# A change to a kernel

A Trainium2 kernel in Tile for eight cores. Each change is traced through the code before it is run; then its result is given, and at the end why.

## The inputs

From the reference program:

~~~python
kernel_name = 'mk_seq_postln_d1_jaxref_r8_f0c93c'
~~~

The reference program's inputs, by name, type and shape, before any split over the cores:

~~~text
L0_attn_x: bfloat16 [8, 512, 256]
L0_attn_Wq: bfloat16 [16, 256, 16]
L0_attn_bq: bfloat16 [16, 16]
L0_attn_Wk: bfloat16 [16, 256, 16]
L0_attn_bk: bfloat16 [16, 16]
L0_attn_Wv: bfloat16 [16, 256, 16]
L0_attn_bv: bfloat16 [16, 16]
L0_attn_Wo: bfloat16 [256, 256]
L0_attn_bo: bfloat16 [256]
L0_ffn_gate_w: bfloat16 [256, 768]
L0_ffn_up_w: bfloat16 [256, 768]
L0_ffn_down_w: bfloat16 [768, 256]
L0_ffn_gate_scale: bfloat16 [768]
L0_ffn_up_scale: bfloat16 [768]
L0_ffn_down_scale: bfloat16 [256]
~~~

## The kernel

This version passes the check below.

~~~python
from concourse import mybir
import concourse.bass as bass
from concourse.masks import make_identity
F32 = mybir.dt.float32
BF = mybir.dt.bfloat16
I32 = mybir.dt.int32
U16 = mybir.dt.uint16
ALU = mybir.AluOpType
ACT = mybir.ActivationFunctionType
ALL = ("core_a", "core_b", "hbm")
EPS = 1e-5
NW = 576
def input_shard_spec():
    return {
        "L0_attn_x": (ALL, None, None),
        "L0_ffn_gate_w": ("hbm", ("core_a", "core_b")),
        "L0_ffn_up_w": ("hbm", ("core_a", "core_b")),
        "L0_ffn_down_w": (None, ALL),
        "L0_ffn_gate_scale": (("core_a", "core_b"),),
        "L0_ffn_up_scale": (("core_a", "core_b"),),
        "L0_ffn_down_scale": (ALL,),
    }
def kernel(tc, ins, outs):
    nc = tc.nc
    with (
        tc.sbuf_pool(name="const", bufs=1) as cp,
        tc.sbuf_pool(name="work", bufs=2) as wp,
        tc.sbuf_pool(name="probs", bufs=4) as pp,
        tc.psum_pool(name="ps_s", bufs=3) as ps_s,
        tc.psum_pool(name="ps_o", bufs=1) as ps_o,
        tc.psum_pool(name="ps_g", bufs=1) as ps_g,
        tc.manual_schedule(),
    ):
        body(tc, nc, ins, outs[0], cp, wp, pp, ps_s, ps_o, ps_g)
def body(tc, nc, ins, out, cp, wp, pp, ps_s, ps_o, ps_g):
    group = [list(range(8))]
    def slot(name):
        return ps_s.tile([128, 2, 512], F32, name=name, tag="s")
    xs = cp.tile([128, 4, 256], BF, name="xs")
    nc.sync.dma_start(out=xs[:], in_=ins["L0_attn_x"][0].rearrange("(b p) c -> p b c", p=128))
    wq, wk, wv = (cp.tile([128, 16, 2, 16], BF, name="w" + n) for n in "qkv")
    for t, n, e in ((wq, "q", nc.scalar), (wk, "k", nc.sync), (wv, "v", nc.scalar)):
        e.dma_start(out=t[:], in_=ins["L0_attn_W" + n].rearrange("h (p j) d -> p h j d", j=2))
    bqk = cp.tile([128, 2, 2], BF, name="bqk")
    for i, n in enumerate("qk"):
        nc.gpsimd.dma_start(
            out=bqk[:, i, :], in_=ins["L0_attn_b" + n].rearrange("(m h) d -> (h d) m", m=2)
        )
    mine = cp.tile([128, NW], BF, name="mine")
    nc.sync.dma_start(out=mine[:, 0:192], in_=ins["L0_ffn_gate_w"][:, :])
    nc.sync.dma_start(out=mine[:, 192:384], in_=ins["L0_ffn_up_w"][:, :])
    dw = ins["L0_ffn_down_w"].rearrange("(q r) o -> r q o", r=192)
    dm = mine[:, 384:576].rearrange("p (k o) -> p k o", k=6)
    nc.sync.dma_start(out=dm[:, 0:4, :], in_=dw[0:128])
    for e in range(2):
        nc.sync.dma_start(out=dm[64 * e : 64 * e + 64, 4:6, :], in_=dw[128:192, e::2, :])
    scl = cp.tile([128, NW], BF, name="scl")
    for n, lo, rep, w in (("gate", 0, 1, 192), ("up", 192, 1, 192), ("down", 384, 6, 32)):
        s = ins[f"L0_ffn_{n}_scale"]
        nc.sync.dma_start(
            out=scl[:, lo : lo + rep * w].rearrange("p (c i) -> p c i", c=rep),
            in_=s[:].unsqueeze(0).unsqueeze(0).broadcast_to([128, rep, w]),
        )
    wo = cp.tile([128, 2, 256], BF, name="wo")
    nc.sync.dma_start(out=wo[:], in_=ins["L0_attn_Wo"].rearrange("(k p) o -> p k o", p=128))
    bvo = cp.tile([128, 2, 256], BF, name="bvo")
    nc.gpsimd.dma_start(
        out=bvo[:, 0, :],
        in_=ins["L0_attn_bv"].rearrange("h d -> (h d)").unsqueeze(0).broadcast_to([128, 256]),
    )
    nc.gpsimd.dma_start(out=bvo[:, 1, :], in_=ins["L0_attn_bo"][:].unsqueeze(0).broadcast_to([128, 256]))
    junk = cp.tile([128, 256], BF, name="junk")
    nc.vector.memset(junk[:], 1.0)
    nhalf = cp.tile([128, 1], F32, name="nhalf")
    nc.vector.memset(nhalf[:], -0.5)
    vx = cp.tile([128, 4, 16, 17], BF, name="vx")
    nc.vector.memset(vx[:, :, :, 16:17], 1.0)
    ident = cp.tile([128, 128], BF, name="ident")
    make_identity(nc, ident[:])
    pidx = cp.tile([128, 1], I32, name="pidx")
    nc.gpsimd.iota(pidx[:], [[0, 1]], base=0, channel_multiplier=1)
    pbit = cp.tile([128, 1], I32, name="pbit")
    nc.vector.tensor_single_scalar(pbit[:], pidx[:], 16, ALU.bitwise_and)
    hmask = cp.tile([128, 2], F32, name="hmask")
    nc.vector.tensor_scalar(hmask[:, 0:1], pbit[:], -1.0 / 16, 1.0, ALU.mult, ALU.add)
    nc.vector.tensor_scalar(hmask[:, 1:2], pbit[:], 1.0 / 16, None, ALU.mult)
    def warm(n):
        w = ps_o.tile([128, 256], F32, name="warm", tag="o")
        for _ in range(n):
            nc.tensor.matmul(w[:], lhsT=junk[:, 0:128], rhs=junk[:], start=True, stop=True)
    warm(12)
    xT = cp.tile([128, 2, 512], BF, name="xT")
    tp = ps_g.tile([128, 2, 4, 128], BF, name="tpx", tag="g")
    for j in range(2):
        for b in range(4):
            nc.tensor.transpose(tp[:, j, b, :], xs[:, b, j::2], ident[:])
    nc.vector.tensor_copy(xT[:, 0, :], tp[:, 0].rearrange("p b t -> p (b t)"))
    nc.scalar.copy(xT[:, 1, :], tp[:, 1].rearrange("p b t -> p (b t)"))
    wqj = cp.tile([128, 2, 16, 16], BF, name="wqj")
    wkj = cp.tile([128, 2, 16, 16], BF, name="wkj")
    nc.vector.tensor_copy(wqj[:, 0], wq[:, :, 0, :])
    nc.scalar.copy(wqj[:, 1], wq[:, :, 1, :])
    warm(4)
    qT = cp.tile([128, 2, 512], BF, name="qT")
    qp = slot("qp")
    for m in range(2):
        for j in range(2):
            nc.tensor.matmul(
                qp[:, m, :], lhsT=wqj[:, j, 8 * m : 8 * m + 8, :], rhs=xT[:, j, :],
                start=(j == 0), stop=(j == 1),
            )
    nc.vector.tensor_scalar(qT[:, 0, :], qp[:, 0, :], bqk[:, 0, 0:1], None, ALU.add)
    nc.scalar.activation(qT[:, 1, :], qp[:, 1, :], ACT.Identity, bias=bqk[:, 0, 1:2])
    kT = cp.tile([128, 2, 2, 512], BF, name="kT")
    kb = cp.tile([128, 2, 2], F32, name="kb")
    nc.vector.tensor_copy(wkj[:, 0], wk[:, :, 0, :])
    nc.scalar.copy(wkj[:, 1], wk[:, :, 1, :])
    for e in range(2):
        nc.vector.tensor_scalar(kb[:, e, :], bqk[:, 1, :], hmask[:, e : e + 1], None, ALU.mult)
    def k_proj(kp, t0, n):
        for m in range(2):
            for j in range(2):
                nc.tensor.matmul(
                    kp[:, m, :], lhsT=wkj[:, j, 8 * m : 8 * m + 8, :], rhs=xT[:, j, t0 : t0 + n],
                    start=(j == 0), stop=(j == 1),
                )
    def k_evac(kp, t0, n, act=False):
        for e in range(2):
            if act and e == 1:
                for m in range(2):
                    nc.scalar.activation(
                        kT[:, e, m, t0 : t0 + n], kp[:, m, :], ACT.Identity,
                        bias=kb[:, e, m : m + 1], scale=hmask[:, e : e + 1],
                    )
            else:
                nc.vector.scalar_tensor_tensor(
                    kT[:, e, :, t0 : t0 + n], kp, hmask[:, e : e + 1],
                    kb[:, e, :].unsqueeze(2).broadcast_to([128, 2, n]), ALU.mult, ALU.add,
                )
    k01 = slot("k01")
    kv = [k01[:, b, 0:256].rearrange("p (m t) -> p m t", m=2) for b in range(2)]
    k_proj(kv[0], 0, 128)
    k_evac(kv[0], 0, 128, act=True)
    k_proj(kv[1], 128, 128)
    def v_proj(vp, b):
        for j in range(2):
            nc.tensor.matmul(
                vp, lhsT=xT[:, j, b * 128 : b * 128 + 128], rhs=wv[:, :, j, :],
                start=(j == 0), stop=(j == 1),
            )
    def v_evac(vp, b, n):
        bias = bvo[:, 0, :].rearrange("p (h d) -> p h d", d=16)
        for i in range(n):
            nc.vector.tensor_tensor(
                vx[:, b + i, :, 0:16], vp[:, i * 256 : i * 256 + 256].rearrange("p (h d) -> p h d", d=16),
                bias, ALU.add,
            )
    mag = cp.tile([128, NW], U16, name="mag")
    wr = cp.tile([128, NW], F32, name="wr")
    w8 = cp.tile([128, NW], BF, name="w8")
    wov = cp.tile([128, NW], BF, name="wov")
    wsc = cp.tile([128, NW], BF, name="wsc")
    wf = cp.tile([128, 8, NW], BF, name="wf")
    xb = cp.tile([128, 4, 256], F32, name="xb")
    def quantize():
        magf = mag[:].bitcast(BF)
        nc.vector.tensor_single_scalar(mag[:], mine[:].bitcast(U16), 0x7F80, ALU.bitwise_and)
        nc.vector.tensor_scalar(mag[:], mag[:], float(0x3C80), float(0x0A40), ALU.max, ALU.add)
        nc.gpsimd.tensor_tensor(wr[:], mine[:], magf, ALU.add)
        nc.gpsimd.tensor_tensor(w8[:], wr[:], magf, ALU.subtract)
        nc.gpsimd.tensor_scalar(wov[:], w8[:], 1.1 * 2.0**119, 0.0, ALU.mult, ALU.add)
        nc.gpsimd.tensor_tensor(wov[:], wov[:], wov[:], ALU.subtract)
        nc.gpsimd.tensor_tensor(w8[:], w8[:], wov[:], ALU.add)
        nc.gpsimd.tensor_tensor(wsc[:], w8[:], scl[:], ALU.mult)
        with tc.collective(replica_groups=group, shared_outs=[wf[:]], sems=1) as cc:
            (recv,) = cc.sems
            inc = cc.remote_dma_broadcast_einops(wf[:], wsc[:], remote_sem=recv, repeat="R p f -> S p R f")
            cc.wait_inc(recv, inc, acquire=[wf[:]])
    quantize()
    rl = cp.tile([128, 4, 16], F32, name="rl")
    pairs = []
    pairs.append((0, [[[0, 1, 8, 9], [2, 3, 10, 11]], [[4, 5, 12, 13], [6, 7, 14, 15]]]))
    for m in range(2):
        pairs.append((1, [[[8 * m + 4 * g, 8 * m + 4 * g + 1], [8 * m + 4 * g + 2, 8 * m + 4 * g + 3]]
                          for g in range(2)]))
    for tb in (2, 3):
        for m in range(2):
            for e in range(2):
                pairs.append((tb, [[[8 * m + 4 * g + e], [8 * m + 4 * g + 2 + e]] for g in range(2)]))
    def hp(tb):
        return 4 >> tb if tb < 2 else 1
    def scores(pi, which=(0, 1)):
        tb, units = pairs[pi]
        hpb, w = hp(tb), (tb + 1) * 128
        views = {}
        for k in which:
            s = slot("s")
            views[k] = s[:, :, 0 : hpb * w].rearrange("p b (h w) -> p b h w", h=hpb)
        for hi in range(hpb):
            for sb in range(tb + 1):
                for k in which:
                    for b in range(2):
                        h = units[k][b][hi]
                        m, g, e = h // 8, (h % 8) // 2, h % 2
                        nc.tensor.matmul(
                            views[k][:, b, hi, sb * 128 : sb * 128 + 128],
                            lhsT=kT[32 * g : 32 * g + 32, e, m, sb * 128 : sb * 128 + 128],
                            rhs=qT[32 * g : 32 * g + 32, m, tb * 128 : tb * 128 + 128],
                            start=True, stop=True,
                        )
        return views
    def probs(pi, view):
        tb = pairs[pi][0]
        hpb, w = hp(tb), (tb + 1) * 128
        p = pp.tile([128, 2, hpb, w], BF, name="p", tag="p")
        nc.scalar.activation(p[:], view, ACT.Exp, scale=0.25)
        diag = p[:, :, :, tb * 128 : tb * 128 + 128]
        nc.gpsimd.affine_select(
            diag, diag, [[0, 2], [0, hpb], [1, 128]], ALU.is_ge, 0.0, base=0, channel_multiplier=-1
        )
        return p
    o_of = {}
    def pv(pi, k, p):
        tb, units = pairs[pi]
        first = tb not in o_of
        if first:
            o_of[tb] = ps_o.tile([128, 16, 17], F32, name="o", tag="o")
        o = o_of[tb]
        for b in range(2):
            for hi in range(hp(tb)):
                h = units[k][b][hi]
                for sb in range(tb + 1):
                    nc.tensor.matmul(
                        o[:, h, :], lhsT=p[:, b, hi, sb * 128 : sb * 128 + 128],
                        rhs=vx[:, sb, h, :], start=first, stop=(sb == tb), skip_group_check=True,
                    )
                    first = False
    st = {}
    def norm(dst, src, res):
        r = wp.tile([128, 256], F32, name="r", bufs=3)
        nc.vector.tensor_tensor(r[:], src, res, ALU.add)
        bs = wp.tile([128, 6], F32, name="bs", bufs=4)
        nc.vector.bn_stats(bs[:], r[:])
        mv = wp.tile([128, 2], F32, name="mv", bufs=4)
        nc.vector.bn_aggr(mv[:], bs[:])
        ve = wp.tile([128, 1], F32, name="ve", bufs=4)
        nc.vector.tensor_single_scalar(ve[:], mv[:, 1:2], EPS, ALU.add)
        rs = wp.tile([128, 1], F32, name="rs", bufs=4)
        nc.gpsimd.tensor_tensor(rs[:], ve[:], nhalf[:], ALU.pow)
        nc.vector.tensor_scalar(dst, r[:], mv[:, 0:1], rs[:], ALU.subtract, ALU.mult)
    def flip(src, name):
        tp = ps_g.tile([128, 2, 128], BF, name="tp", tag="g")
        for k in range(2):
            nc.tensor.transpose(tp[:, k, :], src[:, k * 128 : k * 128 + 128], ident[:])
        t = wp.tile([128, 2, 128], BF, name=name)
        nc.vector.tensor_copy(t[:], tp[:])
        return t
    def a1(tb):
        o = o_of[tb]
        nc.vector.reciprocal(rl[:, tb, :], o[:, :, 16])
        y = wp.tile([128, 16, 16], BF, name="y")
        nc.vector.tensor_tensor(
            y[:], o[:, :, 0:16], rl[:, tb, :].unsqueeze(2).broadcast_to([128, 16, 16]), ALU.mult
        )
        st["y", tb] = y
    def a2(tb):
        yT = flip(st["y", tb][:].rearrange("p h d -> p (h d)"), "yT")
        r = ps_g.tile([128, 256], F32, name="rp", tag="g")
        for k in range(2):
            nc.tensor.matmul(r[:], lhsT=yT[:, k, :], rhs=wo[:, k, :], start=(k == 0), stop=(k == 1))
        x1 = wp.tile([128, 256], BF, name="x1", bufs=3)
        norm(x1[:], r[:], xb[:, tb, :])
        st["x1", tb] = x1
    def a4(tb):
        st["x1T", tb] = flip(st["x1", tb][:], "x1T")
        st["h", tb] = wp.tile([128, 6, 128], BF, name="h")
    def f(tb, half):
        x1T, h = st["x1T", tb], st["h", tb]
        s = slot("gu")
        for v, lo in ((0, 0), (1, 192)):
            for i in range(3):
                k = 3 * half + i
                parts = [(k, 0, 128, 0)] if k < 4 else [
                    (2 * (k - 4) + e, 128, 64, 64 * e) for e in range(2)
                ]
                for c in range(2):
                    for q, col, n, row in parts:
                        nc.tensor.matmul(
                            s[row : row + n, v, i * 128 : i * 128 + 128],
                            lhsT=wf[:, 2 * q + c, lo + col : lo + col + n], rhs=x1T[:, c, :],
                            start=(c == 0), stop=(c == 1), skip_group_check=True,
                        )
        th = wp.tile([128, 384], F32, name="th")
        nc.scalar.activation(th[:], s[:, 0, 0:384], ACT.Tanh, scale=0.5)
        sg = wp.tile([128, 384], F32, name="sg")
        nc.vector.scalar_tensor_tensor(sg[:], th[:], 1.0, s[:, 0, 0:384], ALU.add, ALU.mult)
        nc.vector.scalar_tensor_tensor(
            h[:, 3 * half : 3 * half + 3, :].rearrange("p k t -> p (k t)"), sg[:], 0.5, s[:, 1, 0:384],
            ALU.mult, ALU.mult,
        )
    def d(tb):
        h, x1 = st["h", tb], st["x1", tb]
        r2 = ps_g.tile([128, 256], F32, name="r2", tag="g")
        for k in range(6):
            nc.tensor.matmul(
                r2[:], lhsT=h[:, k, :], rhs=wf[:, :, 384 + 32 * k : 384 + 32 * k + 32],
                start=(k == 0), stop=(k == 5),
            )
        ot = wp.tile([128, 256], BF, name="ot")
        norm(ot[:], r2[:], x1[:])
        oa = wp.tile([128, 8, 256], BF, name="oa")
        with tc.collective(replica_groups=group, shared_outs=[oa[:]], sems=1) as cc:
            (recv,) = cc.sems
            inc = cc.remote_dma_broadcast_einops(oa[:], ot[:], remote_sem=recv, repeat="R p f -> S p R f")
            cc.wait_inc(recv, inc, acquire=[oa[:]])
        nc.sync.dma_start(
            out=out[:, tb * 128 : tb * 128 + 128, :].rearrange("r p c -> p r c"), in_=oa[:]
        )
    P = len(pairs)
    views = {0: scores(0)}
    k_evac(kv[1], 128, 128)
    kv23 = slot("kv23")
    k_proj(kv23[:, 0, :].rearrange("p (m t) -> p m t", m=2), 256, 256)
    for b in range(2):
        v_proj(kv23[:, 1, b * 256 : b * 256 + 256], b)
    v_evac(kv23[:, 1, :], 0, 2)
    k_evac(kv23[:, 0, :].rearrange("p (m t) -> p m t", m=2), 256, 256)
    def startup_tail():
        v23 = ps_g.tile([128, 512], F32, name="v23", tag="g")
        for b in range(2):
            v_proj(v23[:, b * 256 : b * 256 + 256], 2 + b)
        v_evac(v23[:], 2, 2)
        nc.gpsimd.tensor_tensor(
            xb[:], xs[:], bvo[:, 1, :].unsqueeze(1).broadcast_to([128, 4, 256]), ALU.add
        )
    fill = {
        0: [startup_tail],
        1: [lambda: a1(0), lambda: a2(0)],
        2: [lambda: a4(0)],
        3: [lambda: a1(1), lambda: a2(1), lambda: f(0, 0)],
        4: [lambda: a4(1), lambda: f(0, 1)],
        5: [lambda: d(0), lambda: f(1, 0)],
        6: [lambda: f(1, 1), lambda: d(1)],
        7: [lambda: a1(2), lambda: a2(2)],
        8: [lambda: a4(2), lambda: f(2, 0)],
        9: [lambda: f(2, 1)],
        10: [lambda: d(2)],
    }
    for pi in range(P):
        ps = [probs(pi, views[pi][k]) for k in range(2)]
        if pi + 1 < P:
            views[pi + 1] = scores(pi + 1)
        for k in range(2):
            pv(pi, k, ps[k])
        for fn in fill.get(pi, ()):
            fn()
    a1(3)
    a2(3)
    a4(3)
    f(3, 0)
    f(3, 1)
    d(3)
~~~

## The check

Each version is built for the chip and then run in the instruction-level simulator with its race detector on. The run must end, and the outputs must be finite and agree with the reference within bounds. A version can fail by a data race, a semaphore race, a deadlock, NaN or inf, wrong values, a read of memory that it has not written, or a refusal by the build. The simulator fills memory that was never written with NaN and refuses most reads of bytes that still belong to an earlier tile. Tile gives a tile its slot at its first write; tiles of one tag take their slots in the order in which the code first writes them, while other ready work may be reordered; a deadlock over slots is found when the kernel is built. The race detector takes semaphore waits and drains, with what follows from them, as order. Queue order serves between TensorE's matmuls and transposes, except in the row-tile case below; on another engine it does not order a compute instruction's write after an earlier compute instruction's read, whatever the distance. It also counts as data races, when nothing orders them, two engines on one PSUM bank and 32-partition quadrant, reads included; two matmuls from different row tiles of one tiling mode into one bank and quadrant; and two Pool instructions in which different Q7 cores both read or both write the same 16 partitions, the cores being counted from each operand's start partition. A wait on an engine's compute instruction covers its earlier compute instructions. Most reads of SBUF or PSUM bytes last written under another tensor's name are refused, padding included.

## Change 1, to the kernel above

~~~diff
--- before.py
+++ after.py
@@ -10,6 +10,7 @@
 ALL = ("core_a", "core_b", "hbm")
 EPS = 1e-5
 NW = 576
+OVF = 1.1 * 2.0**119
 def input_shard_spec():
     return {
         "L0_attn_x": (ALL, None, None),
@@ -20,27 +21,122 @@
         "L0_ffn_up_scale": (("core_a", "core_b"),),
         "L0_ffn_down_scale": (ALL,),
     }
+class Plan:
+    HOP = 0.12
+    def __init__(self, caps):
+        self.caps = caps
+        self.ops = {}
+    def add(self, name, eng, dur, deps, fn=None, acq=(), frees=(), mode=None, at=0.0, bias=0.0):
+        assert name not in self.ops, name
+        self.ops[name] = dict(eng=eng, dur=dur, deps=list(deps), fn=fn, acq=acq, frees=frees, mode=mode, at=at, bias=bias)
+    def order(self):
+        ops = self.ops
+        users = {n: [] for n in ops}
+        for n, o in ops.items():
+            for d in o["deps"]:
+                users[d].append(n)
+        prio = {}
+        def rank(n):
+            if n not in prio:
+                prio[n] = ops[n]["dur"] + max([rank(u) + self.HOP for u in users[n]], default=0.0)
+            return prio[n]
+        for n in ops:
+            rank(n)
+        freed_by = {}
+        for n, o in ops.items():
+            for key in o["frees"]:
+                freed_by.setdefault(key, []).append(n)
+        end, start, seq = {}, {}, []
+        free = {}
+        mode = {}
+        allocs = {t: [] for t in self.caps}
+        def earliest(n):
+            o = ops[n]
+            t = max(free.get(o["eng"], 0.0), o["at"])
+            for d in o["deps"]:
+                if d not in end:
+                    return None
+                t = max(t, end[d] + (self.HOP if o["eng"] != "none" else 0))
+            need = {}
+            for tag, key in o["acq"]:
+                i = len(allocs[tag]) + need.get(tag, 0) - self.caps[tag]
+                need[tag] = need.get(tag, 0) + 1
+                if i >= 0:
+                    if i >= len(allocs[tag]):
+                        return None
+                    for f in freed_by[allocs[tag][i]]:
+                        if f not in end:
+                            return None
+                        t = max(t, end[f] + self.HOP)
+            return t
+        todo = list(ops)
+        while todo:
+            cand = {}
+            for n in todo:
+                t = earliest(n)
+                if t is not None:
+                    cand.setdefault(ops[n]["eng"], []).append((t, n))
+            assert cand, [n for n in todo][:12]
+            eng = min(cand, key=lambda e: min(cand[e])[0])
+            t0 = min(cand[eng])[0]
+            best = max(
+                (c for c in cand[eng] if c[0] <= t0 + 0.1),
+                key=lambda c: prio[c[1]] + ops[c[1]]["bias"] - 2.0 * (c[0] - t0)
+                + (0.3 if ops[c[1]]["mode"] == mode.get(eng) else 0.0),
+            )
+            t, n = best
+            o = ops[n]
+            dur = o["dur"]
+            if o["mode"] and mode.get(eng) not in (None, o["mode"]):
+                dur += 0.1
+            if o["mode"]:
+                mode[eng] = o["mode"]
+            for tag, key in o["acq"]:
+                allocs[tag].append(key)
+            start[n], end[n] = t, t + dur
+            free[eng] = max(free.get(eng, 0.0), t + dur) if eng != "none" else 0.0
+            seq.append(n)
+            todo.remove(n)
+        self.start, self.end = start, end
+        return seq
 def kernel(tc, ins, outs):
     nc = tc.nc
     with (
         tc.sbuf_pool(name="const", bufs=1) as cp,
         tc.sbuf_pool(name="work", bufs=2) as wp,
-        tc.sbuf_pool(name="probs", bufs=4) as pp,
-        tc.psum_pool(name="ps_s", bufs=3) as ps_s,
+        tc.sbuf_pool(name="probs", bufs=8) as pp,
+        tc.psum_pool(name="ps_s", bufs=2) as ps_s,
         tc.psum_pool(name="ps_o", bufs=1) as ps_o,
-        tc.psum_pool(name="ps_g", bufs=1) as ps_g,
+        tc.psum_pool(name="ps_g", bufs=3) as ps_g,
         tc.manual_schedule(),
     ):
-        body(tc, nc, ins, outs[0], cp, wp, pp, ps_s, ps_o, ps_g)
+        plan = body(tc, nc, ins, outs[0], cp, wp, pp, ps_s, ps_o, ps_g)
+        for name in plan.order():
+            fn = plan.ops[name]["fn"]
+            if fn:
+                fn()
 def body(tc, nc, ins, out, cp, wp, pp, ps_s, ps_o, ps_g):
     group = [list(range(8))]
+    plan = Plan({"s": 2, "g": 3, "o": 1, "p": 8})
+    add = plan.add
+    T = {}
     def slot(name):
         return ps_s.tile([128, 2, 512], F32, name=name, tag="s")
+    def gtile(shape, dt, name):
+        return ps_g.tile(shape, dt, name=name, tag="g")
+    ident = cp.tile([128, 128], BF, name="ident")
+    make_identity(nc, ident[:])
+    pidx = cp.tile([128, 1], I32, name="pidx")
+    nc.gpsimd.iota(pidx[:], [[0, 1]], base=0, channel_multiplier=1)
     xs = cp.tile([128, 4, 256], BF, name="xs")
-    nc.sync.dma_start(out=xs[:], in_=ins["L0_attn_x"][0].rearrange("(b p) c -> p b c", p=128))
+    xin = ins["L0_attn_x"][0].rearrange("(b p) c -> p b c", p=128)
     wq, wk, wv = (cp.tile([128, 16, 2, 16], BF, name="w" + n) for n in "qkv")
-    for t, n, e in ((wq, "q", nc.scalar), (wk, "k", nc.sync), (wv, "v", nc.scalar)):
-        e.dma_start(out=t[:], in_=ins["L0_attn_W" + n].rearrange("h (p j) d -> p h j d", j=2))
+    win = {n: ins["L0_attn_W" + n].rearrange("h (p j) d -> p h j d", j=2) for n in "qkv"}
+    nc.sync.dma_start(out=xs[:, 0, :], in_=xin[:, 0, :])
+    nc.scalar.dma_start(out=wq[:], in_=win["q"])
+    nc.sync.dma_start(out=wk[:], in_=win["k"])
+    nc.scalar.dma_start(out=xs[:, 1:4, :], in_=xin[:, 1:4, :])
+    nc.sync.dma_start(out=wv[:], in_=win["v"])
     bqk = cp.tile([128, 2, 2], BF, name="bqk")
     for i, n in enumerate("qk"):
         nc.gpsimd.dma_start(
@@ -61,24 +157,20 @@
             out=scl[:, lo : lo + rep * w].rearrange("p (c i) -> p c i", c=rep),
             in_=s[:].unsqueeze(0).unsqueeze(0).broadcast_to([128, rep, w]),
         )
-    wo = cp.tile([128, 2, 256], BF, name="wo")
-    nc.sync.dma_start(out=wo[:], in_=ins["L0_attn_Wo"].rearrange("(k p) o -> p k o", p=128))
     bvo = cp.tile([128, 2, 256], BF, name="bvo")
     nc.gpsimd.dma_start(
         out=bvo[:, 0, :],
         in_=ins["L0_attn_bv"].rearrange("h d -> (h d)").unsqueeze(0).broadcast_to([128, 256]),
     )
     nc.gpsimd.dma_start(out=bvo[:, 1, :], in_=ins["L0_attn_bo"][:].unsqueeze(0).broadcast_to([128, 256]))
+    wo = cp.tile([128, 2, 256], BF, name="wo")
+    nc.sync.dma_start(out=wo[:], in_=ins["L0_attn_Wo"].rearrange("(k p) o -> p k o", p=128))
     junk = cp.tile([128, 256], BF, name="junk")
     nc.vector.memset(junk[:], 1.0)
     nhalf = cp.tile([128, 1], F32, name="nhalf")
     nc.vector.memset(nhalf[:], -0.5)
     vx = cp.tile([128, 4, 16, 17], BF, name="vx")
     nc.vector.memset(vx[:, :, :, 16:17], 1.0)
-    ident = cp.tile([128, 128], BF, name="ident")
-    make_identity(nc, ident[:])
-    pidx = cp.tile([128, 1], I32, name="pidx")
-    nc.gpsimd.iota(pidx[:], [[0, 1]], base=0, channel_multiplier=1)
     pbit = cp.tile([128, 1], I32, name="pbit")
     nc.vector.tensor_single_scalar(pbit[:], pidx[:], 16, ALU.bitwise_and)
     hmask = cp.tile([128, 2], F32, name="hmask")
@@ -88,95 +180,121 @@
         w = ps_o.tile([128, 256], F32, name="warm", tag="o")
         for _ in range(n):
             nc.tensor.matmul(w[:], lhsT=junk[:, 0:128], rhs=junk[:], start=True, stop=True)
-    warm(12)
+    warm(8)
+    for n, t in (("x0", 11.0), ("wq", 11.9), ("wk", 12.8), ("bqk", 12.6), ("x1", 13.4), ("wv", 14.3),
+                 ("mine", 15.4), ("scl", 17.0), ("bvo", 15.5), ("wo", 17.6)):
+        add("L" + n, "none", 0.0, [], at=t)
     xT = cp.tile([128, 2, 512], BF, name="xT")
-    tp = ps_g.tile([128, 2, 4, 128], BF, name="tpx", tag="g")
-    for j in range(2):
-        for b in range(4):
-            nc.tensor.transpose(tp[:, j, b, :], xs[:, b, j::2], ident[:])
-    nc.vector.tensor_copy(xT[:, 0, :], tp[:, 0].rearrange("p b t -> p (b t)"))
-    nc.scalar.copy(xT[:, 1, :], tp[:, 1].rearrange("p b t -> p (b t)"))
     wqj = cp.tile([128, 2, 16, 16], BF, name="wqj")
     wkj = cp.tile([128, 2, 16, 16], BF, name="wkj")
-    nc.vector.tensor_copy(wqj[:, 0], wq[:, :, 0, :])
-    nc.scalar.copy(wqj[:, 1], wq[:, :, 1, :])
-    warm(4)
     qT = cp.tile([128, 2, 512], BF, name="qT")
-    qp = slot("qp")
-    for m in range(2):
-        for j in range(2):
-            nc.tensor.matmul(
-                qp[:, m, :], lhsT=wqj[:, j, 8 * m : 8 * m + 8, :], rhs=xT[:, j, :],
-                start=(j == 0), stop=(j == 1),
-            )
-    nc.vector.tensor_scalar(qT[:, 0, :], qp[:, 0, :], bqk[:, 0, 0:1], None, ALU.add)
-    nc.scalar.activation(qT[:, 1, :], qp[:, 1, :], ACT.Identity, bias=bqk[:, 0, 1:2])
     kT = cp.tile([128, 2, 2, 512], BF, name="kT")
     kb = cp.tile([128, 2, 2], F32, name="kb")
-    nc.vector.tensor_copy(wkj[:, 0], wk[:, :, 0, :])
-    nc.scalar.copy(wkj[:, 1], wk[:, :, 1, :])
-    for e in range(2):
-        nc.vector.tensor_scalar(kb[:, e, :], bqk[:, 1, :], hmask[:, e : e + 1], None, ALU.mult)
-    def k_proj(kp, t0, n):
+    xb = cp.tile([128, 4, 256], F32, name="xb")
+    def f_kb():
+        for e in range(2):
+            nc.vector.tensor_scalar(kb[:, e, :], bqk[:, 1, :], hmask[:, e : e + 1], None, ALU.mult)
+    add("kb", "DVE", 0.14, ["Lbqk"], f_kb)
+    for j in range(2):
+        add(f"wqj{j}", "DVE", 0.135, ["Lwq"], lambda j=j: nc.vector.tensor_copy(wqj[:, j], wq[:, :, j, :]))
+        add(f"wkj{j}", "DVE", 0.135, ["Lwk"], lambda j=j: nc.vector.tensor_copy(wkj[:, j], wk[:, :, j, :]))
+    def f_xt(b):
+        tp = T["xt", b] = gtile([128, 2, 128], BF, "tpx")
+        for j in range(2):
+            nc.tensor.transpose(tp[:, j, :], xs[:, b, j::2], ident[:])
+    def f_xc(b):
+        (nc.scalar.copy if b % 2 else nc.vector.tensor_copy)(xT[:, :, b * 128 : b * 128 + 128], T["xt", b][:])
+    def f_qp(b, w, name):
+        p = T[name, b] = gtile([128, 2, 128], F32, name)
         for m in range(2):
             for j in range(2):
                 nc.tensor.matmul(
-                    kp[:, m, :], lhsT=wkj[:, j, 8 * m : 8 * m + 8, :], rhs=xT[:, j, t0 : t0 + n],
+                    p[:, m, :], lhsT=w[:, j, 8 * m : 8 * m + 8, :], rhs=xT[:, j, b * 128 : b * 128 + 128],
                     start=(j == 0), stop=(j == 1),
                 )
-    def k_evac(kp, t0, n, act=False):
-        for e in range(2):
-            if act and e == 1:
-                for m in range(2):
-                    nc.scalar.activation(
-                        kT[:, e, m, t0 : t0 + n], kp[:, m, :], ACT.Identity,
-                        bias=kb[:, e, m : m + 1], scale=hmask[:, e : e + 1],
-                    )
-            else:
-                nc.vector.scalar_tensor_tensor(
-                    kT[:, e, :, t0 : t0 + n], kp, hmask[:, e : e + 1],
-                    kb[:, e, :].unsqueeze(2).broadcast_to([128, 2, n]), ALU.mult, ALU.add,
+    def f_qe(b):
+        nc.vector.tensor_tensor(
+            qT[:, :, b * 128 : b * 128 + 128], T["qp", b][:],
+            bqk[:, 0, :].unsqueeze(2).broadcast_to([128, 2, 128]), ALU.add,
+        )
+    def f_ke(b, e):
+        kp = T["kp", b]
+        if e == 1 and b < 2:
+            for m in range(2):
+                nc.scalar.activation(
+                    kT[:, e, m, b * 128 : b * 128 + 128], kp[:, m, :], ACT.Identity,
+                    bias=kb[:, e, m : m + 1], scale=hmask[:, e : e + 1],
                 )
-    k01 = slot("k01")
-    kv = [k01[:, b, 0:256].rearrange("p (m t) -> p m t", m=2) for b in range(2)]
-    k_proj(kv[0], 0, 128)
-    k_evac(kv[0], 0, 128, act=True)
-    k_proj(kv[1], 128, 128)
-    def v_proj(vp, b):
+        else:
+            nc.vector.scalar_tensor_tensor(
+                kT[:, e, :, b * 128 : b * 128 + 128], kp[:], hmask[:, e : e + 1],
+                kb[:, e, :].unsqueeze(2).broadcast_to([128, 2, 128]), ALU.mult, ALU.add,
+            )
+    def f_vp(b):
+        p = T["vp", b] = gtile([128, 256], F32, "vp")
         for j in range(2):
             nc.tensor.matmul(
-                vp, lhsT=xT[:, j, b * 128 : b * 128 + 128], rhs=wv[:, :, j, :],
+                p[:], lhsT=xT[:, j, b * 128 : b * 128 + 128], rhs=wv[:, :, j, :],
                 start=(j == 0), stop=(j == 1),
             )
-    def v_evac(vp, b, n):
-        bias = bvo[:, 0, :].rearrange("p (h d) -> p h d", d=16)
-        for i in range(n):
-            nc.vector.tensor_tensor(
-                vx[:, b + i, :, 0:16], vp[:, i * 256 : i * 256 + 256].rearrange("p (h d) -> p h d", d=16),
-                bias, ALU.add,
-            )
+    def f_ve(b):
+        nc.vector.tensor_tensor(
+            vx[:, b, :, 0:16], T["vp", b][:].rearrange("p (h d) -> p h d", d=16),
+            bvo[:, 0, :].rearrange("p (h d) -> p h d", d=16), ALU.add,
+        )
+    for b in range(4):
+        lx = "Lx0" if b == 0 else "Lx1"
+        add(f"xt{b}", "PE", 0.22, [lx], lambda b=b: f_xt(b), acq=[("g", f"xt{b}")], mode="f")
+        add(f"xc{b}", "ACT" if b % 2 else "DVE", 0.26 if b % 2 else 0.2, [f"xt{b}"], lambda b=b: f_xc(b), frees=[f"xt{b}"])
+        add(f"qp{b}", "PE", 0.43, [f"xc{b}", "wqj0", "wqj1"], lambda b=b: f_qp(b, wqj, "qp"),
+            acq=[("g", f"qp{b}")], mode="f")
+        add(f"qe{b}", "DVE", 0.335, [f"qp{b}", "Lbqk"], lambda b=b: f_qe(b), frees=[f"qp{b}"])
+        add(f"kp{b}", "PE", 0.43, [f"xc{b}", "wkj0", "wkj1"], lambda b=b: f_qp(b, wkj, "kp"),
+            acq=[("g", f"kp{b}")], mode="f")
+        for e in range(2):
+            add(f"ke{b}{e}", "ACT" if e and b < 2 else "DVE", 0.4, [f"kp{b}", "kb"],
+                lambda b=b, e=e: f_ke(b, e), frees=[f"kp{b}"])
+        add(f"vp{b}", "PE", 0.43, [f"xc{b}", "Lwv"], lambda b=b: f_vp(b), acq=[("g", f"vp{b}")], mode="f")
+        add(f"ve{b}", "DVE", 0.335, [f"vp{b}", "Lbvo"], lambda b=b: f_ve(b), frees=[f"vp{b}"])
+        add(f"xb{b}", "Pool", 0.55, [lx, "Lbvo"], lambda b=b: nc.gpsimd.tensor_tensor(
+            xb[:, b, :], xs[:, b, :], bvo[:, 1, :], ALU.add))
     mag = cp.tile([128, NW], U16, name="mag")
     wr = cp.tile([128, NW], F32, name="wr")
     w8 = cp.tile([128, NW], BF, name="w8")
     wov = cp.tile([128, NW], BF, name="wov")
     wsc = cp.tile([128, NW], BF, name="wsc")
     wf = cp.tile([128, 8, NW], BF, name="wf")
-    xb = cp.tile([128, 4, 256], F32, name="xb")
-    def quantize():
-        magf = mag[:].bitcast(BF)
-        nc.vector.tensor_single_scalar(mag[:], mine[:].bitcast(U16), 0x7F80, ALU.bitwise_and)
-        nc.vector.tensor_scalar(mag[:], mag[:], float(0x3C80), float(0x0A40), ALU.max, ALU.add)
-        nc.gpsimd.tensor_tensor(wr[:], mine[:], magf, ALU.add)
-        nc.gpsimd.tensor_tensor(w8[:], wr[:], magf, ALU.subtract)
-        nc.gpsimd.tensor_scalar(wov[:], w8[:], 1.1 * 2.0**119, 0.0, ALU.mult, ALU.add)
-        nc.gpsimd.tensor_tensor(wov[:], wov[:], wov[:], ALU.subtract)
-        nc.gpsimd.tensor_tensor(w8[:], w8[:], wov[:], ALU.add)
-        nc.gpsimd.tensor_tensor(wsc[:], w8[:], scl[:], ALU.mult)
-        with tc.collective(replica_groups=group, shared_outs=[wf[:]], sems=1) as cc:
+    wc = cp.tile([128, 2, 2, 2, 128], BF, name="wc")
+    magf = mag[:].bitcast(BF)
+    add("z0", "DVE", 0.22, ["Lmine"], lambda: nc.vector.tensor_single_scalar(
+        mag[:], mine[:].bitcast(U16), 0x7F80, ALU.bitwise_and))
+    add("z1", "DVE", 0.22, ["z0"], lambda: nc.vector.tensor_scalar(
+        mag[:], mag[:], float(0x3C80), float(0x0A40), ALU.max, ALU.add))
+    add("z2", "DVE", 0.66, ["z1"], lambda: nc.vector.tensor_tensor(wr[:], mine[:], magf, ALU.add))
+    add("z3", "DVE", 0.66, ["z2"], lambda: nc.vector.tensor_tensor(w8[:], wr[:], magf, ALU.subtract))
+    add("z4", "DVE", 0.2, ["z3"], lambda: nc.vector.tensor_scalar(
+        wov[:], w8[:], OVF, 1.0 / OVF, ALU.mult, ALU.mult))
+    add("z5", "DVE", 0.35, ["z4", "Lscl"], lambda: nc.vector.tensor_tensor(wsc[:], wov[:], scl[:], ALU.mult))
+    def gather(dst, src):
+        with tc.collective(replica_groups=group, shared_outs=[dst], sems=1) as cc:
             (recv,) = cc.sems
-            inc = cc.remote_dma_broadcast_einops(wf[:], wsc[:], remote_sem=recv, repeat="R p f -> S p R f")
-            cc.wait_inc(recv, inc, acquire=[wf[:]])
-    quantize()
+            inc = cc.remote_dma_broadcast_einops(dst, src, remote_sem=recv, repeat="R p f -> S p R f")
+            cc.wait_inc(recv, inc, acquire=[dst])
+    add("zg", "Pool", 0.4, ["z5"], lambda: gather(wf[:], wsc[:]))
+    add("zw", "none", 4.6, ["zg"])
+    def f_wc(v):
+        for j in range(2):
+            lo = 192 * v + 128
+            nc.vector.tensor_copy(
+                wc[:, v, :, j, :].rearrange("p c (e i) -> p c e i", e=2),
+                wf[:, 4 * j : 4 * j + 4, lo : lo + 64].rearrange("p (e c) i -> p c e i", c=2),
+            )
+    for v in range(2):
+        add(f"wc{v}", "DVE", 0.4, ["zw"], lambda v=v: f_wc(v))
+    def wgu(v, k, c):
+        if k < 4:
+            return wf[:, 2 * k + c, 192 * v : 192 * v + 128]
+        return wc[:, v, c, k - 4, :]
     rl = cp.tile([128, 4, 16], F32, name="rl")
     pairs = []
     pairs.append((0, [[[0, 1, 8, 9], [2, 3, 10, 11]], [[4, 5, 12, 13], [6, 7, 14, 15]]]))
@@ -189,43 +307,39 @@
                 pairs.append((tb, [[[8 * m + 4 * g + e], [8 * m + 4 * g + 2 + e]] for g in range(2)]))
     def hp(tb):
         return 4 >> tb if tb < 2 else 1
-    def scores(pi, which=(0, 1)):
+    def f_s(pi, k):
         tb, units = pairs[pi]
         hpb, w = hp(tb), (tb + 1) * 128
-        views = {}
-        for k in which:
-            s = slot("s")
-            views[k] = s[:, :, 0 : hpb * w].rearrange("p b (h w) -> p b h w", h=hpb)
+        view = slot("s")[:, :, 0 : hpb * w].rearrange("p b (h w) -> p b h w", h=hpb)
+        T["s", pi, k] = view
         for hi in range(hpb):
             for sb in range(tb + 1):
-                for k in which:
-                    for b in range(2):
-                        h = units[k][b][hi]
-                        m, g, e = h // 8, (h % 8) // 2, h % 2
-                        nc.tensor.matmul(
-                            views[k][:, b, hi, sb * 128 : sb * 128 + 128],
-                            lhsT=kT[32 * g : 32 * g + 32, e, m, sb * 128 : sb * 128 + 128],
-                            rhs=qT[32 * g : 32 * g + 32, m, tb * 128 : tb * 128 + 128],
-                            start=True, stop=True,
-                        )
-        return views
-    def probs(pi, view):
+                for b in range(2):
+                    h = units[k][b][hi]
+                    m, g, e = h // 8, (h % 8) // 2, h % 2
+                    nc.tensor.matmul(
+                        view[:, b, hi, sb * 128 : sb * 128 + 128],
+                        lhsT=kT[32 * g : 32 * g + 32, e, m, sb * 128 : sb * 128 + 128],
+                        rhs=qT[32 * g : 32 * g + 32, m, tb * 128 : tb * 128 + 128],
+                        start=True, stop=True,
+                    )
+    def f_e(pi, k):
         tb = pairs[pi][0]
-        hpb, w = hp(tb), (tb + 1) * 128
-        p = pp.tile([128, 2, hpb, w], BF, name="p", tag="p")
-        nc.scalar.activation(p[:], view, ACT.Exp, scale=0.25)
-        diag = p[:, :, :, tb * 128 : tb * 128 + 128]
+        p = T["p", pi, k] = pp.tile([128, 2, hp(tb), (tb + 1) * 128], BF, name="p", tag="p")
+        nc.scalar.activation(p[:], T["s", pi, k], ACT.Exp, scale=0.25)
+    def f_m(pi, k):
+        tb = pairs[pi][0]
+        diag = T["p", pi, k][:, :, :, tb * 128 : tb * 128 + 128]
         nc.gpsimd.affine_select(
-            diag, diag, [[0, 2], [0, hpb], [1, 128]], ALU.is_ge, 0.0, base=0, channel_multiplier=-1
-        )
-        return p
-    o_of = {}
-    def pv(pi, k, p):
+            diag, diag, [[0, 2], [0, hp(tb)], [1, 128]], ALU.is_ge, 0.0, base=0, channel_multiplier=-1
+        )
+    def f_pv(pi, k):
         tb, units = pairs[pi]
-        first = tb not in o_of
+        p = T["p", pi, k]
+        first = ("o", tb) not in T
         if first:
-            o_of[tb] = ps_o.tile([128, 16, 17], F32, name="o", tag="o")
-        o = o_of[tb]
+            T["o", tb] = ps_o.tile([128, 16, 17], F32, name="o", tag="o")
+        o = T["o", tb]
         for b in range(2):
             for hi in range(hp(tb)):
                 h = units[k][b][hi]
@@ -235,128 +349,137 @@
                         rhs=vx[:, sb, h, :], start=first, stop=(sb == tb), skip_group_check=True,
                     )
                     first = False
-    st = {}
-    def norm(dst, src, res):
-        r = wp.tile([128, 256], F32, name="r", bufs=3)
-        nc.vector.tensor_tensor(r[:], src, res, ALU.add)
-        bs = wp.tile([128, 6], F32, name="bs", bufs=4)
-        nc.vector.bn_stats(bs[:], r[:])
-        mv = wp.tile([128, 2], F32, name="mv", bufs=4)
-        nc.vector.bn_aggr(mv[:], bs[:])
-        ve = wp.tile([128, 1], F32, name="ve", bufs=4)
-        nc.vector.tensor_single_scalar(ve[:], mv[:, 1:2], EPS, ALU.add)
-        rs = wp.tile([128, 1], F32, name="rs", bufs=4)
-        nc.gpsimd.tensor_tensor(rs[:], ve[:], nhalf[:], ALU.pow)
-        nc.vector.tensor_scalar(dst, r[:], mv[:, 0:1], rs[:], ALU.subtract, ALU.mult)
-    def flip(src, name):
-        tp = ps_g.tile([128, 2, 128], BF, name="tp", tag="g")
+    pvs = {tb: [] for tb in range(4)}
+    last_exp = None
+    for pi, (tb, units) in enumerate(pairs):
+        hpb, w = hp(tb), (tb + 1) * 128
+        nmm = 4 * hpb * (tb + 1)
+        deps = [f"qe{tb}"] + [f"ke{b}{e}" for b in range(tb + 1) for e in range(2)]
         for k in range(2):
-            nc.tensor.transpose(tp[:, k, :], src[:, k * 128 : k * 128 + 128], ident[:])
-        t = wp.tile([128, 2, 128], BF, name=name)
-        nc.vector.tensor_copy(t[:], tp[:])
-        return t
-    def a1(tb):
-        o = o_of[tb]
-        nc.vector.reciprocal(rl[:, tb, :], o[:, :, 16])
-        y = wp.tile([128, 16, 16], BF, name="y")
+            prev = [f"s{pi}0"] if k else [f"s{pi - 1}1"] if pi else []
+            add(f"s{pi}{k}", "PE", nmm * 0.1 / 4 + 0.05, deps + prev, lambda pi=pi, k=k: f_s(pi, k),
+                acq=[("s", f"s{pi}{k}")], mode="q", bias=8.0)
+            add(f"e{pi}{k}", "ACT", 0.05 + 2 * hpb * w / 1200, [f"s{pi}{k}"] + ([last_exp] if last_exp else []),
+                lambda pi=pi, k=k: f_e(pi, k), acq=[("p", f"p{pi}{k}")], frees=[f"s{pi}{k}"], bias=8.0)
+            last_exp = f"e{pi}{k}"
+            add(f"m{pi}{k}", "Pool", 0.1 + 2 * hpb * 128 / 1100, [f"e{pi}{k}"], lambda pi=pi, k=k: f_m(pi, k))
+            first = not pvs[tb]
+            add(f"v{pi}{k}", "PE", 0.027 * 2 * hpb * (tb + 1), [f"m{pi}{k}"] + [f"ve{b}" for b in range(tb + 1)]
+                + (pvs[tb][-1:] or (pvs[tb - 1][-1:] if tb else [])), lambda pi=pi, k=k: f_pv(pi, k),
+                acq=[("o", f"o{tb}")] if first else (), frees=[f"p{pi}{k}"], mode="f")
+            pvs[tb].append(f"v{pi}{k}")
+    def norm(n, tb, src, freed, dst, res, deps):
+        key = (n, tb)
+        def f_r():
+            r = wp.tile([128, 256], F32, name="r", bufs=3)
+            nc.vector.tensor_tensor(r[:], T[src, tb], res(), ALU.add)
+            T[key, "r"] = r[:]
+        def f_bs():
+            bs = T[key, "bs"] = wp.tile([128, 6], F32, name="bs", bufs=4)
+            nc.vector.bn_stats(bs[:], T[key, "r"])
+        def f_mv():
+            mv = T[key, "mv"] = wp.tile([128, 2], F32, name="mv", bufs=4)
+            nc.vector.bn_aggr(mv[:], T[key, "bs"][:])
+        def f_rs():
+            rs = T[key, "rs"] = wp.tile([128, 1], F32, name="rs", bufs=4)
+            nc.gpsimd.scalar_tensor_tensor(rs[:], T[key, "mv"][:, 1:2], EPS, nhalf[:], ALU.add, ALU.pow)
+        def f_n():
+            t = T[dst, tb] = wp.tile([128, 256], BF, name=dst, bufs=3)
+            nc.vector.tensor_scalar(
+                t[:], T[key, "r"], T[key, "mv"][:, 0:1], T[key, "rs"][:], ALU.subtract, ALU.mult
+            )
+        add(f"{n}r{tb}", "DVE", 0.335, deps, f_r, frees=[freed])
+        add(f"{n}b{tb}", "DVE", 0.335, [f"{n}r{tb}"], f_bs)
+        add(f"{n}v{tb}", "DVE", 0.075, [f"{n}b{tb}"], f_mv)
+        add(f"{n}p{tb}", "Pool", 0.6, [f"{n}v{tb}"], f_rs)
+        add(f"{dst}{tb}", "DVE", 0.323, [f"{n}p{tb}"], f_n)
+    def flip(src, dst, tb, dep):
+        def f_t():
+            tp = T["tp" + src, tb] = gtile([128, 2, 128], BF, "tp")
+            s = T[src, tb]
+            for k in range(2):
+                nc.tensor.transpose(tp[:, k, :], s[:, k * 128 : k * 128 + 128], ident[:])
+        def f_c():
+            t = T[dst, tb] = wp.tile([128, 2, 128], BF, name=dst)
+            nc.vector.tensor_copy(t[:], T["tp" + src, tb][:])
+        add(f"t{src}{tb}", "PE", 0.22, [dep], f_t, acq=[("g", f"t{src}{tb}")], mode="f")
+        add(f"{dst}{tb}", "DVE", 0.2, [f"t{src}{tb}"], f_c, frees=[f"t{src}{tb}"])
+    def f_rl(tb):
+        nc.vector.reciprocal(rl[:, tb, :], T["o", tb][:, :, 16])
+    def f_y(tb):
+        y = wp.tile([128, 256], BF, name="y")
         nc.vector.tensor_tensor(
-            y[:], o[:, :, 0:16], rl[:, tb, :].unsqueeze(2).broadcast_to([128, 16, 16]), ALU.mult
-        )
-        st["y", tb] = y
-    def a2(tb):
-        yT = flip(st["y", tb][:].rearrange("p h d -> p (h d)"), "yT")
-        r = ps_g.tile([128, 256], F32, name="rp", tag="g")
+            y[:].rearrange("p (h d) -> p h d", d=16), T["o", tb][:, :, 0:16],
+            rl[:, tb, :].unsqueeze(2).broadcast_to([128, 16, 16]), ALU.mult,
+        )
+        T["y", tb] = y
+    def f_wo(tb):
+        r = T["rp", tb] = gtile([128, 256], F32, "rp")[:]
         for k in range(2):
-            nc.tensor.matmul(r[:], lhsT=yT[:, k, :], rhs=wo[:, k, :], start=(k == 0), stop=(k == 1))
-        x1 = wp.tile([128, 256], BF, name="x1", bufs=3)
-        norm(x1[:], r[:], xb[:, tb, :])
-        st["x1", tb] = x1
-    def a4(tb):
-        st["x1T", tb] = flip(st["x1", tb][:], "x1T")
-        st["h", tb] = wp.tile([128, 6, 128], BF, name="h")
-    def f(tb, half):
-        x1T, h = st["x1T", tb], st["h", tb]
-        s = slot("gu")
-        for v, lo in ((0, 0), (1, 192)):
+            nc.tensor.matmul(r, lhsT=T["yT", tb][:, k, :], rhs=wo[:, k, :], start=(k == 0), stop=(k == 1))
+    def f_gu(tb, i):
+        s = T["gu", tb, i] = gtile([128, 2, 256], F32, "gu")
+        for v in range(2):
+            for j in range(2):
+                for c in range(2):
+                    nc.tensor.matmul(
+                        s[:, v, j * 128 : j * 128 + 128], lhsT=wgu(v, 2 * i + j, c),
+                        rhs=T["x1T", tb][:, c, :], start=(c == 0), stop=(c == 1),
+                    )
+    def f_th(tb, i):
+        th = T["th", tb, i] = wp.tile([128, 256], F32, name="th", bufs=3)
+        nc.scalar.activation(th[:], T["gu", tb, i][:, 0, :], ACT.Tanh, scale=0.5)
+    def f_sg(tb, i):
+        sg = T["sg", tb, i] = wp.tile([128, 256], F32, name="sg")
+        nc.vector.scalar_tensor_tensor(
+            sg[:], T["th", tb, i][:], 1.0, T["gu", tb, i][:, 0, :], ALU.add, ALU.mult
+        )
+    def f_h(tb, i):
+        h = T["h", tb, i] = wp.tile([128, 256], BF, name="h", bufs=6)
+        nc.vector.scalar_tensor_tensor(
+            h[:], T["sg", tb, i][:], 0.5, T["gu", tb, i][:, 1, :], ALU.mult, ALU.mult
+        )
+    def f_d(tb, i):
+        if i == 0:
+            T["r2", tb] = slot("r2")[:, 0, 0:256] if tb == 3 else gtile([128, 256], F32, "r2")[:]
+        for j in range(2):
+            k = 2 * i + j
+            nc.tensor.matmul(
+                T["r2", tb], lhsT=T["h", tb, i][:, j * 128 : j * 128 + 128],
+                rhs=wf[:, :, 384 + 32 * k : 384 + 32 * k + 32], start=(k == 0), stop=(k == 5),
+            )
+    def f_out(tb):
+        oa = T["oa", tb] = wp.tile([128, 8, 256], BF, name="oa")
+        gather(oa[:], T["ot", tb][:])
+    def f_st(tb):
+        nc.sync.dma_start(
+            out=out[:, tb * 128 : tb * 128 + 128, :].rearrange("r p c -> p r c"), in_=T["oa", tb][:]
+        )
+    for tb in range(4):
+        add(f"rl{tb}", "DVE", 0.165, pvs[tb][-1:], lambda tb=tb: f_rl(tb))
+        add(f"y{tb}", "DVE", 0.335, [f"rl{tb}"], lambda tb=tb: f_y(tb), frees=[f"o{tb}"])
+        flip("y", "yT", tb, f"y{tb}")
+        add(f"wo{tb}", "PE", 0.43, [f"yT{tb}", "Lwo"], lambda tb=tb: f_wo(tb), acq=[("g", f"rp{tb}")], mode="f")
+        norm("n", tb, "rp", f"rp{tb}", "x1", lambda tb=tb: xb[:, tb, :], [f"wo{tb}", f"xb{tb}"])
+        flip("x1", "x1T", tb, f"x1{tb}")
+        for i in range(3):
+            hk = f"{tb}{i}"
+            add(f"gu{hk}", "PE", 0.86, [f"x1T{tb}", "zw"] + (["wc0", "wc1"] if i == 2 else []),
+                lambda tb=tb, i=i: f_gu(tb, i), acq=[("g", f"gu{hk}")], mode="f")
+            add(f"th{hk}", "ACT", 0.264, [f"gu{hk}"], lambda tb=tb, i=i: f_th(tb, i))
+            add(f"sg{hk}", "DVE", 0.335, [f"th{hk}"], lambda tb=tb, i=i: f_sg(tb, i))
+            add(f"h{hk}", "DVE", 0.335, [f"sg{hk}"], lambda tb=tb, i=i: f_h(tb, i), frees=[f"gu{hk}"])
+            add(f"d{hk}", "PE", 0.43, ([f"h{tb}{j}" for j in range(3)] if tb < 3 else [f"h{hk}"]) + ([f"d{tb}{i - 1}"] if i else []),
+                lambda tb=tb, i=i: f_d(tb, i), acq=() if i else [("s" if tb == 3 else "g", f"r2{tb}")], mode="f")
+        norm("w", tb, "r2", f"r2{tb}", "ot", lambda tb=tb: T["x1", tb][:], [f"d{tb}2"])
+        add(f"ag{tb}", "Pool", 0.2, [f"ot{tb}"], lambda tb=tb: f_out(tb))
+        add(f"aw{tb}", "none", 2.8, [f"ag{tb}"])
+        add(f"st{tb}", "SP", 0.4, [f"aw{tb}"], lambda tb=tb: f_st(tb))
+        add(f"sw{tb}", "none", 3.3, [f"st{tb}"])
+    for tb in range(4):
+        for n in ("rl", "y", "ty", "yT", "wo", "nr", "nb", "nv", "np", "x1", "tx1", "x1T", "wr", "wb", "wv", "wp", "ot", "ag"):
+            plan.ops[f"{n}{tb}"]["bias"] = 3.0 * (3 - tb)
+        for n in ("gu", "th", "sg", "h", "d"):
             for i in range(3):
-                k = 3 * half + i
-                parts = [(k, 0, 128, 0)] if k < 4 else [
-                    (2 * (k - 4) + e, 128, 64, 64 * e) for e in range(2)
-                ]
-                for c in range(2):
-                    for q, col, n, row in parts:
-                        nc.tensor.matmul(
-                            s[row : row + n, v, i * 128 : i * 128 + 128],
-                            lhsT=wf[:, 2 * q + c, lo + col : lo + col + n], rhs=x1T[:, c, :],
-                            start=(c == 0), stop=(c == 1), skip_group_check=True,
-                        )
-        th = wp.tile([128, 384], F32, name="th")
-        nc.scalar.activation(th[:], s[:, 0, 0:384], ACT.Tanh, scale=0.5)
-        sg = wp.tile([128, 384], F32, name="sg")
-        nc.vector.scalar_tensor_tensor(sg[:], th[:], 1.0, s[:, 0, 0:384], ALU.add, ALU.mult)
-        nc.vector.scalar_tensor_tensor(
-            h[:, 3 * half : 3 * half + 3, :].rearrange("p k t -> p (k t)"), sg[:], 0.5, s[:, 1, 0:384],
-            ALU.mult, ALU.mult,
-        )
-    def d(tb):
-        h, x1 = st["h", tb], st["x1", tb]
-        r2 = ps_g.tile([128, 256], F32, name="r2", tag="g")
-        for k in range(6):
-            nc.tensor.matmul(
-                r2[:], lhsT=h[:, k, :], rhs=wf[:, :, 384 + 32 * k : 384 + 32 * k + 32],
-                start=(k == 0), stop=(k == 5),
-            )
-        ot = wp.tile([128, 256], BF, name="ot")
-        norm(ot[:], r2[:], x1[:])
-        oa = wp.tile([128, 8, 256], BF, name="oa")
-        with tc.collective(replica_groups=group, shared_outs=[oa[:]], sems=1) as cc:
-            (recv,) = cc.sems
-            inc = cc.remote_dma_broadcast_einops(oa[:], ot[:], remote_sem=recv, repeat="R p f -> S p R f")
-            cc.wait_inc(recv, inc, acquire=[oa[:]])
-        nc.sync.dma_start(
-            out=out[:, tb * 128 : tb * 128 + 128, :].rearrange("r p c -> p r c"), in_=oa[:]
-        )
-    P = len(pairs)
-    views = {0: scores(0)}
-    k_evac(kv[1], 128, 128)
-    kv23 = slot("kv23")
-    k_proj(kv23[:, 0, :].rearrange("p (m t) -> p m t", m=2), 256, 256)
-    for b in range(2):
-        v_proj(kv23[:, 1, b * 256 : b * 256 + 256], b)
-    v_evac(kv23[:, 1, :], 0, 2)
-    k_evac(kv23[:, 0, :].rearrange("p (m t) -> p m t", m=2), 256, 256)
-    def startup_tail():
-        v23 = ps_g.tile([128, 512], F32, name="v23", tag="g")
-        for b in range(2):
-            v_proj(v23[:, b * 256 : b * 256 + 256], 2 + b)
-        v_evac(v23[:], 2, 2)
-        nc.gpsimd.tensor_tensor(
-            xb[:], xs[:], bvo[:, 1, :].unsqueeze(1).broadcast_to([128, 4, 256]), ALU.add
-        )
-    fill = {
-        0: [startup_tail],
-        1: [lambda: a1(0), lambda: a2(0)],
-        2: [lambda: a4(0)],
-        3: [lambda: a1(1), lambda: a2(1), lambda: f(0, 0)],
-        4: [lambda: a4(1), lambda: f(0, 1)],
-        5: [lambda: d(0), lambda: f(1, 0)],
-        6: [lambda: f(1, 1), lambda: d(1)],
-        7: [lambda: a1(2), lambda: a2(2)],
-        8: [lambda: a4(2), lambda: f(2, 0)],
-        9: [lambda: f(2, 1)],
-        10: [lambda: d(2)],
-    }
-    for pi in range(P):
-        ps = [probs(pi, views[pi][k]) for k in range(2)]
-        if pi + 1 < P:
-            views[pi + 1] = scores(pi + 1)
-        for k in range(2):
-            pv(pi, k, ps[k])
-        for fn in fill.get(pi, ()):
-            fn()
-    a1(3)
-    a2(3)
-    a4(3)
-    f(3, 0)
-    f(3, 1)
-    d(3)
+                plan.ops[f"{n}{tb}{i}"]["bias"] = 3.0 * (3 - tb)
+    return plan
~~~

### Trace

1. Hunks in order.
 - `OVF` names the constant 1.1·2^119.
 - `Plan` is a Python list scheduler over ops with engine, duration, deps, and slot tags `s`, `g`, `o`, `p`.
 - Pools: `probs` 4→8, `ps_s` 3→2, `ps_g` 1→3; the body fills the plan and `kernel` calls each `fn` in plan order.
 - `xs` loads as two DMAs; `ident` and `pidx` move up; `wo` loads later; one warm-up of 8 replaces 12 and 4.
 - Projections go per 128-token block through `g` tiles.
 - Quantization moves to VectorE; the overflow steps become one two-multiply op.
 - `wc` (new) holds repacked gate/up columns for k = 4, 5.
 - Scores, exp, mask and pv become ops; FFN goes in three pieces of two k; `r2` of tb 3 takes an `s` slot.
 - `norm` folds the EPS add into a Pool `scalar_tensor_tensor`; `x1` and `ot` share `norm`'s writer, bufs 3; `h` is 6 tiles of [128, 256].

2. PSUM space. `ps_s`: [128, 2, 512] F32 is 4096 B, two banks, times 2 = 4. `ps_o` is 1, `ps_g` 3 at one bank each. The largest `g` tile is `gu` [128, 2, 256] F32 = 2048 B. Total 8 of 8 banks. Probs are 2048 B × 8 = 16 KiB per partition; the rest of SBUF grows little (`wc` is 2048 B).

3. Does the plan build? Names of the form `s{pi}{k}` run `s00`…`s101`; pi=1,k=0 is `s10` and pi=10,k=0 is `s100`, distinct. Norm `w` gives `wr0`, `wb0`, `wv0`, `wp0`; weights are `wo0`, `wc0`, `wqj0`. No repeat meets `assert name not in self.ops`. Every dep name exists (`Lx0`, `Lx1`, `zw`, and so on). An op is emitted only once all deps have an end, so T entries exist before use: `f_h` after `sg`, `f_rs` after `nv`, `f_n` after `np`.

4. Are tagged slots freed before reuse in the emitted order? `earliest` returns None until every op in `freed_by[allocs[tag][i]]` is emitted. Frees: xt by `xc`, qp by `qe`, kp by both `ke`, vp by `ve`, ty by `yT`, rp by `nr`, tx1 by `x1T`, gu by `h`, r2 by `wr`, s by `e`, p by `v`, o by `y`. Each is the last reader: `th` and `sg` precede `h`, `rl` precedes `y`. The `warm` tile in `o` comes first and has no reader, only TensorE writes.

5. Can `g` jam the plan? For tb < 3, `d{tb}0` waits for all three `h`, so r2 takes a bank only after its gu banks are free. For tb 3, `d30` may start after `h30` while `gu31` still needs a bank, but r2 sits in `s`. All scores of tb 3 are emitted before `x13`, so that `s` slot gets freed by `e`. No cycle.

6. Untracked tags include `th` 3, `sg` 2, `h` 6, `r` 3, `x1T` 2, `oa` 2. The plan does not hold these, so emitting a third `sg` before the first `h` would be a slot deadlock. Suspicion: `sg02` outranks `h00`, since its rank is `h02`'s plus 0.455, and both have bias 9. It needs `th00`, `th01`, `th02` done while `h00` still waits. `gu` costs 0.86 on TensorE, so unbacklogged pieces arrive 0.86 apart. During attention each exp starts 0.12 after the last, outside the 0.1 window, so one `th` slips in per exp of about 0.7 to 0.9. `h00` is ready 0.12 after `sg00` and needs only 0.335. VectorE would have to be kept by higher scores for nearly two microseconds.

7. Could another chain do that? Chains such as `rl2`, `y2`, `yT2`, `nr2` score around 20 to 23 against about 19.6 for `h00`, but they are serial and break for TensorE transposes needing a `g` bank. With three gu pieces holding all three banks, those chains stall and VectorE falls to `h`. A jam looks unlikely, though the full order was not executed by hand.

8. The others by estimated times. Scores start near 14, 22 exps end near 36; `zw` ends near 25. `x1T2` comes near 32, `gu02` near 28, so its slot is free. `h20` comes near 35, `d0*` near 30. `x13` follows `wr0` by several microseconds. `ag2` (about 40) needs `st0`; `ag0` near 33 puts `st0` near 36. `r` with three: four norms would have to overlap at about 2 each, which the spacing of the tbs prevents.

9. Row tiles in `f_s`. Bank b of slot k at pi 0: heads 0,1,8,9 all give g = 0; 2,3,10,11 give 1; k=1 gives 2 and 3. For tb 1, heads 8m+4g and +1 share one row group; tb 2 and 3 have one head per bank. Thus no two row tiles share a bank inside a tile. A later tile in that bank waits for the exp that read it, and the exp waited for the matmuls.

10. Accumulation bits. In `f_gu`, the order v, j, c finishes each 128-column group (c = 0 start, c = 1 add) before the next start clears the bank's bits; the Trainium skill's PSUM page says only bits are cleared, not data. `f_qp` does the same per m. `f_pv` uses start only on the first matmul of tb, and the chain `pvs[tb][-1:]` keeps that order. In `f_d` one r2 group spans k 0..5, ordered by `d{tb}{i-1}`; for tb 3 nothing else enters that bank.

11. Two engines in one bank: `ke` on ScalarE and VectorE both read `kp`; `th` and `sg` both read `gu`. These are accesses to one tile, which Tile serializes by bank.

12. `wc` indices. Input 4j+2e+c at columns 192v+128..+64 goes to [v, c, j, 64e+i]. The old code took 2q+c with q = 2(k−4)+e and row 64e: the same element. `wgu` reads `wc[:, v, c, k - 4, :]` only for i = 2, whose deps include `wc0` and `wc1`. The down product keeps k = 2i+j against columns 384+32k, matching.

13. Quantization. `w8·OVF` then `·1/OVF` in fp32: 1/OVF is about 1.4e-36, a normal number, and the few-bit value survives the bf16 output. An overflow above about 465 gives inf where it gave NaN; normal weights do not reach it. VectorE computes in fp32, so adding and subtracting `magf` rounds as intended; `wr` stays F32.

14. Operands. `f_qe` has one PSUM input and a step-0 bias. The Pool `scalar_tensor_tensor` with add and pow takes SBUF only; pow already ran on Pool as `tensor_tensor`, and the Trainium skill does not say whether the fused form is legal there. Positional arguments match the VectorE use. This remains a build risk.

15. Weighing. No certain fault appears. The risks are the untracked `sg` slots, where timing and `g` limits work against the third write, and the Pool fused op. The riskiest new access is `f_sg` writing a rotated slot; it is held back by `frees=[f"gu{hk}"]` on `h`, which limits live pieces, and by the spacing of `gu`. The forecast is a pass; a slot deadlock is the next most likely outcome.

Verdict before the run: it passes the check (chance of passing: 66 in 100).

### Result

The version was refused by the build.

~~~text
ValueError: I-492: Engine Pool is invalid for TensorScalarPtr instruction. Must be DVE. A scalar_tensor_tensor runs only on the Vector engine (DVE), and the compiler refuses the program. Use nc.vector.scalar_tensor_tensor
~~~

## Why change 1 failed

Another version passed the same check. Against the failing version:

~~~diff
--- before.py
+++ after.py
@@ -380,9 +380,10 @@
         def f_mv():
             mv = T[key, "mv"] = wp.tile([128, 2], F32, name="mv", bufs=4)
             nc.vector.bn_aggr(mv[:], T[key, "bs"][:])
+            nc.vector.tensor_single_scalar(mv[:, 1:2], mv[:, 1:2], EPS, ALU.add)
         def f_rs():
             rs = T[key, "rs"] = wp.tile([128, 1], F32, name="rs", bufs=4)
-            nc.gpsimd.scalar_tensor_tensor(rs[:], T[key, "mv"][:, 1:2], EPS, nhalf[:], ALU.add, ALU.pow)
+            nc.gpsimd.tensor_tensor(rs[:], T[key, "mv"][:, 1:2], nhalf[:], ALU.pow)
         def f_n():
             t = T[dst, tb] = wp.tile([128, 256], BF, name=dst, bufs=3)
             nc.vector.tensor_scalar(
@@ -390,7 +391,7 @@
             )
         add(f"{n}r{tb}", "DVE", 0.335, deps, f_r, frees=[freed])
         add(f"{n}b{tb}", "DVE", 0.335, [f"{n}r{tb}"], f_bs)
-        add(f"{n}v{tb}", "DVE", 0.075, [f"{n}b{tb}"], f_mv)
+        add(f"{n}v{tb}", "DVE", 0.27, [f"{n}b{tb}"], f_mv)
         add(f"{n}p{tb}", "Pool", 0.6, [f"{n}v{tb}"], f_rs)
         add(f"{dst}{tb}", "DVE", 0.323, [f"{n}p{tb}"], f_n)
     def flip(src, dst, tb, dep):
~~~

The change folds the epsilon add and the power of `norm` into one Pool instruction: `nc.gpsimd.scalar_tensor_tensor(rs[:], T[key, "mv"][:, 1:2], EPS, nhalf[:], ALU.add, ALU.pow)`. The message names the rule. A `scalar_tensor_tensor` is the instruction it calls TensorScalarPtr, and it "Must be DVE"; Pool is refused. The rule comes from the message.

The line lies in `f_rs`, which `norm` registers as `{n}p{tb}` on Pool. `norm` is called twice for each of the four `tb`, so the kernel holds eight such instructions. Every other `scalar_tensor_tensor` in the version (`f_ke`, `f_sg`, `f_h`) is issued through `nc.vector`. The shapes, all [128, 1] F32 in SBUF, play no part in the message.

The passing kernel split the work: `nc.vector.tensor_single_scalar(ve[:], mv[:, 1:2], EPS, ALU.add)`, then `nc.gpsimd.tensor_tensor(rs[:], ve[:], nhalf[:], ALU.pow)`. The repair restores that split. It adds EPS in place on `mv[:, 1:2]` inside `f_mv` on VectorE, and `f_rs` becomes a two-tensor `pow` on Pool. That is a cure, since the illegal instruction is gone and the value stays (variance + EPS)^-0.5. The mean in column 0 is untouched. The duration 0.075 → 0.27 only feeds the planner's estimate.

On a chip. The build refuses this version, so no program exists and nothing reaches a chip.

The trace in hindsight. Step 14 went wrong. It reached the line, noted that the fused form's legality on Pool was not stated, and left it as "a build risk"; step 15 then forecast a pass. Its supports were that `pow` "already ran on Pool as `tensor_tensor`" and that positional arguments matched the VectorE use. Neither bears on which engine takes the instruction: an ALU operation being legal in one Pool instruction does not make another instruction kind legal there. The printed code gave a hint: every `scalar_tensor_tensor` of the passing kernel is on `nc.vector`, and the fused line was the only one that the change issued on `nc.gpsimd`.

Step 13 is loose: with `OVF` of 1.1·2^119, overflow starts at about 2^128/OVF = 465, as it says, but its claim that "normal weights do not reach it" rests on no printed line.

Steps 6 to 8 judged the untracked tags by rough timings without running the order. The scores in step 7 are also off: from the printed durations, `HOP` and biases, rank plus bias is about 11.4 + 9 = 20.4 for `h00`, not 19.6, and about 21.1, 20.8, 20.1 and 19.2 for `rl2`, `y2`, `yT2` and `nr2`, so only the first two outrank it. The passing version keeps those tags and builds, though with `nv` at 0.27 its planned order may differ.

To carry over. When a change moves an instruction to another engine or fuses two into one, check that this instruction kind, not just its ALU operation, is accepted on that engine; a `scalar_tensor_tensor` is accepted only on VectorE.
